# A change to a kernel

A Trainium2 kernel in Tile. Each change is traced through the code before it is run; then its result is given, and at the end why.

## The inputs

The reference program's inputs, by name, type and shape:

~~~text
L0_attn_x: float32 [1, 2048, 256]
L0_attn_W_qkv: float32 [256, 768]
L0_attn_W_o: float32 [256, 256]
L0_ffn_w_gate_up: float32 [2048, 256]
L0_ffn_w_proj: float32 [256, 1024]
L1_attn_Wq: float32 [256, 256]
L1_attn_bq: float32 [256]
L1_attn_Wk: float32 [256, 256]
L1_attn_bk: float32 [256]
L1_attn_Wv: float32 [256, 256]
L1_attn_bv: float32 [256]
L1_attn_Wo: float32 [256, 256]
L1_attn_bo: float32 [256]
L1_ffn_w_gate: float32 [256, 1024]
L1_ffn_w_up: float32 [256, 1024]
L1_ffn_w_down: float32 [1024, 256]
~~~

## The kernel

This version passes the check below. Parts that the changes do not touch are left out, as marked.

~~~python
from collections import deque
from contextlib import ExitStack
import ml_dtypes
import numpy as np
import concourse.bass as bass
import concourse.tile as tile
from concourse import mybir
from concourse._compat import with_exitstack
from concourse.masks import make_identity
F32 = mybir.dt.float32
BF16 = mybir.dt.bfloat16
AF = mybir.ActivationFunctionType
ALU = mybir.AluOpType
AX = mybir.AxisListType
PSUM = bass.MemoryType.PSUM
P = 128
S = 2048
E = 256
DC = E // P
H = 16
D = E // H
SLOT = 32
G = 4
F = 1024
FC = F // P
CH = 512
NCH = S // CH
T = CH // P
ORDER = (1, 2, 3, 0)
HALF = 64
MASK = -1.0e30
RB = D
RM = D + 1
@with_exitstack
def macaron_kernel(ctx: ExitStack, tc: tile.TileContext, a, out):
    nc = tc.nc
    cpool = ctx.enter_context(tc.tile_pool(name="const", bufs=1))
    wpool = ctx.enter_context(tc.tile_pool(name="weights", bufs=1))
    xpool = ctx.enter_context(tc.tile_pool(name="x", bufs=1))
    ps2 = ctx.enter_context(tc.tile_pool(name="ps2", bufs=2, space=PSUM))
    ps3 = ctx.enter_context(tc.tile_pool(name="ps3", bufs=3, space=PSUM))
    ps1 = ctx.enter_context(tc.tile_pool(name="ps1", bufs=1, space=PSUM))
    def ps_pair(name):
        return ps2.tile([P, 2, CH], F32, tag="pair", name=name)
    def ps_one(name):
        return ps3.tile([P, CH], F32, tag="one", name=name)
    def ps_acc(name):
        return ps1.tile([P, CH], F32, tag="acc", name=name)
# ... lines 49 to 58 left out
    xs = [xpool.tile([P, DC, CH], F32, tag=f"x{c}", name=f"x{c}") for c in range(NCH)]
    xns = [xpool.tile([P, DC, CH], F32, tag=f"xn{c}", name=f"xn{c}") for c in range(NCH)]
    def load_x(c, engine):
        engine.dma_start(
            out=xs[c], in_=a["xT"][:, c * CH : (c + 1) * CH].rearrange("(dc p) s -> p dc s", p=P)
        )
    ident = cpool.tile([P, P], F32, name="ident")
    make_identity(nc, ident)
    mask_w = cpool.tile([P, CH], BF16, name="mask_w")
# ... lines 68 to 72 left out
    half_m = cpool.tile([P, P], BF16, name="half_m")
# ... lines 74 to 76 left out
    mean_m = cpool.tile([P, P], F32, name="mean_m")
    nc.vector.memset(mean_m, 1.0 / E)
    ones_m = cpool.tile([P, P], F32, name="ones_m")
    nc.vector.memset(ones_m, 1.0)
    eps_ln = cpool.tile([P, 1], F32, name="eps_ln")
    nc.vector.memset(eps_ln, 1e-5)
    eps_rms = cpool.tile([P, 1], F32, name="eps_rms")
    nc.vector.memset(eps_rms, 4 * float(np.finfo(np.float32).eps))
    lpool = ctx.enter_context(tc.tile_pool(name="ln", bufs=1))
    ffn0_scope = ExitStack()
    w0pool = ffn0_scope.enter_context(tc.tile_pool(name="weights0", bufs=1, side="right"))
    wgu0 = w0pool.tile([P, DC, 2 * F], BF16, name="wgu0")
    wp0 = w0pool.tile([P, FC, E], BF16, name="wp0")
    slope4 = w0pool.tile([P, H], F32, name="slope4")
    base4 = w0pool.tile([P, NCH, H], F32, name="base4")
    alibi = w0pool.tile([P, H, T * NCH], F32, name="alibi")
    jcol = w0pool.tile([P, S // P], F32, name="jcol")
    block_of = w0pool.tile([P, P], BF16, name="block_of")
    later_block = w0pool.tile([P, P], BF16, name="later_block")
    raw_scope = ExitStack()
    rp = raw_scope.enter_context(tc.tile_pool(name="quant_raw", bufs=6))
    qp = raw_scope.enter_context(tc.tile_pool(name="quant", bufs=3))
    def quantize(i):
        if i < 4 * DC:
            n, dc = (0, 2, 1, 3)[i // DC], i % DC
            raw = rp.tile([P, 512], F32, tag="raw", name=f"raw{i}")
# ... lines 103 to 106 left out
        else:
            n = i - 4 * DC
            raw = rp.tile([P, 2, E], F32, tag="raw", name=f"raw{i}")
# ... lines 110 to 115 left out
        aw = qp.tile([P, 512], BF16, tag="aw", bufs=4, name=f"aw{i}")
        nc.scalar.activation(aw, raw, AF.Abs)
        sg = qp.tile([P, 512], BF16, tag="sg", bufs=4, name=f"sg{i}")
# ... lines 119 to 123 left out
        sc = qp.tile([P, 512], BF16, tag="sc", name=f"sc{i}")
        nc.vector.tensor_scalar(sc, ps, 1.0 / 64.0, 1e-8, ALU.mult, ALU.max)
        big = qp.tile([P, 512], BF16, tag="big", name=f"big{i}")
        nc.vector.scalar_tensor_tensor(big, sc, 257.0 / 512.0, aw, ALU.mult, ALU.is_lt)
        df = qp.tile([P, 512], BF16, tag="df", name=f"df{i}")
        nc.vector.tensor_tensor(df, sc, aw, ALU.subtract)
        q = qp.tile([P, 512], BF16, tag="q", name=f"q{i}")
        nc.vector.tensor_tensor(q, big, sg, ALU.mult)
        wh = qp.tile([P, 512], BF16, tag="wh", name=f"wh{i}")
# ... lines 133 to 135 left out
    def load_attn(layer):
        wqkv = wpool.tile([P, DC, 3 * E], F32, tag="wqkv", name=f"wqkv{layer}")
        nc.sync.dma_start(out=wqkv, in_=a[f"w_qkv{layer}"].rearrange("(dc p) f -> p dc f", p=P))
        wo = wpool.tile([P, G // 2, E], F32, tag="wo", name=f"wo{layer}")
        nc.sync.dma_start(out=wo, in_=a[f"w_o{layer}"].rearrange("(q p) d -> p q d", p=P))
        return wqkv, wo
    background = deque()
    held = deque()
    pending = [0] * NCH
    def draw(work):
        while work and next(work[0], "end") == "end":
            work.popleft()
    def pull():
        for work in list(background)[:2]:
            if next(work, "end") == "end":
                background.remove(work)
    def ready(c):
        while pending[c]:
            pull()
    def root(ps, eps, scale, name):
        tt = lpool.tile([P, CH // SLOT, SLOT], F32, tag="tt", name=f"tt_{name}")
        nc.vector.transpose(tt.rearrange("p b s -> p (b s)"), ps)
        r = lpool.tile([P, CH // SLOT], F32, tag="r", bufs=3, name=f"r_{name}")
        nc.scalar.activation(r, tt[:, :, 0], AF.Sqrt, bias=eps, scale=scale)
        return r
    def spread(r, pool, bufs, name):
        nc.vector.reciprocal(r, r)
        sd = pool.tile([P, CH], F32, tag="sd", bufs=bufs, name=f"sd_{name}")
        nc.vector.transpose(
            sd.rearrange("p (b s) -> p b s", s=SLOT),
            r.unsqueeze(2).to_broadcast([P, CH // SLOT, SLOT]),
        )
        return sd
    def high(t):
        t = t.bitcast(BF16)
        return t.rearrange(
            "p a (n two) -> p a n two" if len(t.shape) == 3 else "p (n two) -> p n two", two=2
        )[..., 1]
    def low(t):
        t = t.bitcast(BF16)
        return t.rearrange(
            "p a (n two) -> p a n two" if len(t.shape) == 3 else "p (n two) -> p n two", two=2
        )[..., 0]
    def split(c, hp, name):
        xn = xns[c]
        mid = hp.tile([P, DC, CH], F32, tag="xmid", bufs=2, name=f"xm_{name}")
        nc.vector.tensor_tensor(mid, xn, high(xn), ALU.subtract)
        nc.vector.tensor_tensor(low(xn), mid, high(mid), ALU.subtract)
        return high(xn), high(mid), low(xn)
    def layernorm(c, name):
        pending[c] += 1
        def pieces():
            x, xn = xs[c], xns[c]
            s = lpool.tile([P, CH], F32, tag="s", bufs=2, name=f"s_{name}")
            nc.gpsimd.tensor_tensor(s, x[:, 0, :], x[:, 1, :], ALU.add)
            yield
            yield
            pm = ps_one(f"pm_{name}")
            nc.tensor.matmul(pm, lhsT=mean_m, rhs=s, start=True, stop=True)
            xc = lpool.tile([P, DC, CH], F32, tag="xc", bufs=2, name=f"xc_{name}")
            nc.vector.tensor_tensor(
                xc, x, pm.unsqueeze(1).to_broadcast([P, DC, CH]), ALU.subtract
            )
            nc.scalar.activation(xn, xc, AF.Square)
            v = lpool.tile([P, CH], F32, tag="s", bufs=2, name=f"v_{name}")
            nc.gpsimd.tensor_tensor(v, xn[:, 0, :], xn[:, 1, :], ALU.add)
            yield
            yield
            pv = ps_one(f"pv_{name}")
            nc.tensor.matmul(pv, lhsT=mean_m, rhs=v, start=True, stop=True)
            r = root(pv, eps_ln, 1.0, f"ln_{name}")
            yield
            sd = spread(r, lpool, 2, f"ln_{name}")
            for dc in range(DC):
                nc.gpsimd.tensor_tensor(xn[:, dc, :], xc[:, dc, :], sd, ALU.mult)
            pending[c] -= 1
            yield
        return pieces()
    def gate_up(xn, wgu, f, name):
        pg = ps_pair(f"pg_{name}")
        for half in range(2):
            for dc in range(DC):
                nc.tensor.matmul(
                    pg[:, half, :],
                    lhsT=wgu[:, dc, half * F + f * P : half * F + (f + 1) * P],
                    rhs=xn[:, dc, :],
                    start=dc == 0,
                    stop=dc == DC - 1,
                )
        return pg
    def down(po, h, w, dc, fs):
        for f in fs:
            nc.tensor.matmul(
                po,
                lhsT=w[:, f, dc * P : (dc + 1) * P],
                rhs=h[:, f, :],
                start=f == 0,
                stop=f == FC - 1,
            )
# ... lines 235 to 247 left out
    def member(pg, to, hp, name):
        sl = hp.tile([P, CH], F32, tag="sl", bufs=2, name=f"sl_{name}")
        nc.scalar.activation(sl, pg[:, 0, :], AF.Silu)
        nc.vector.tensor_tensor(to, sl, pg[:, 1, :], ALU.mult)
    def steps0(c, xp, h, hp, name):
        ss = hp.tile([P, CH], F32, tag="ss", bufs=2, name=f"ss_{name}")
        mids = [hp.tile([P, 4, CH], F32, tag="hr", bufs=4, name=f"hm_{name}_{q}") for q in range(2)]
        def last_part(f):
            m = mids[f // 4][:, f % 4, :]
            nc.vector.tensor_tensor(low(h[:, f, :]), m, high(m), ALU.subtract)
        for f in range(FC):
# ... lines 259 to 263 left out
            else:
                sq = hp.tile([P, CH], F32, tag="sq", bufs=2, name=f"sq_{name}_{f}")
# ... lines 266 to 274 left out
    def tail0(c, ss, parts, hp, name):
# ... lines 276 to 281 left out
        for dc in range(DC):
# ... lines 283 to 292 left out
            y = hp.tile([P, CH], F32, tag="y", bufs=1, name=f"y_{name}_{dc}")
# ... lines 294 to 296 left out
    def steps1(c, h, hp, name, sparse):
        for q in range(FC // 4):
            hr = hp.tile([P, 4, CH], F32, tag="hr", bufs=4, name=f"hr_{name}_{q}")
            for r in range(4):
                f = 4 * q + r
                member(gate_up(xns[c], w1[0], f, f"{name}_{f}"), hr[:, r, :], hp, f"{name}_{f}")
                if r == 3:
                    sparse.append(sparsify(h[:, 4 * q : 4 * q + 4, :], hr, hp, f"{name}_{q}"))
                yield
    def sparsify(h, hr, hp, name):
        ab = h
        nc.scalar.activation(ab, hr, AF.Abs)
        ge = hp.tile([P, 6, CH], BF16, tag="ge", bufs=1, name=f"ge_{name}")
        at = 0
# ... lines 311 to 321 left out
        ct = hp.tile([P, 4, CH], BF16, tag="ct", bufs=2, name=f"ct_{name}")
# ... lines 323 to 337 left out
    def tail1(c, h, name, at_end):
        pos = [ps_acc(f"po_{name}_0"), ps_one(f"po_{name}_1")]
        for fs in (range(FC // 2), range(FC // 2, FC)) if at_end else (range(FC),):
            for dc in range(DC):
                down(pos[dc], h, w1[1], dc, fs)
                if fs[-1] == FC - 1:
                    nc.vector.scalar_tensor_tensor(
                        xs[c][:, dc, :], pos[dc], 0.5, xs[c][:, dc, :], ALU.mult, ALU.add
                    )
                yield
    def feed_forwards(stages):
        with tc.tile_pool(name=f"ffn_{stages[0][1]}", bufs=1) as hp:
            tail = None
            sparse = deque()
            xp = None
            for s, (kind, stage, order) in enumerate(stages):
                for at, c in enumerate(order):
                    ready(c)
                    name = f"{stage}_{c}"
                    h = hp.tile([P, FC, CH], F32, tag="h", bufs=2, name=f"h_{name}")
                    if kind == 0:
                        work = steps0(c, xp or split(c, hp, name), h, hp, name)
                        xp = None
                    else:
                        work = steps1(c, h, hp, name, sparse)
                    for f in range(FC):
                        next(work)
                        quantize_on()
                        pull()
                        if tail and f in tail[0]:
                            next(tail[1])
                            if f == tail[0][-1]:
                                tail[2]()
                                tail = None
                        draw(sparse)
                        quantize_on()
                        if kind == 0 and f >= FC - 2 and not xp and at + 1 < NCH:
                            b = order[at + 1]
                            if not pending[b]:
                                xp = split(b, hp, f"{stage}_{b}")
                    def done(c=c, s=s):
                        if s == len(stages) - 1:
                            ending(c, stages[s][1])
                        else:
                            background.append(layernorm(c, f"{stages[s + 1][1]}_{c}"))
                    if kind == 0:
                        try:
                            next(work)
                        except StopIteration as end:
                            tail = ((0, 1, 2, 3), tail0(c, *end.value, hp, name), done)
                    else:
                        last = s == len(stages) - 1 and c == order[-1]
                        tail = ((4, 5), tail1(c, h, name, last), done)
            for k, _ in enumerate(tail[1]):
                while k == 1 and sparse:
                    draw(sparse)
            tail[2]()
    def attention(layer, following):
        wqkv, wo = attn_w[layer]
        VW = D + 1
        with ExitStack() as st:
            kv = st.enter_context(tc.tile_pool(name=f"kv{layer}", bufs=1))
            ap = st.enter_context(tc.tile_pool(name=f"at{layer}", bufs=2))
            kT = [
                kv.tile([P, G, CH], F32, tag=f"kT{c}", name=f"kT{layer}_{c}") for c in range(NCH)
            ]
            va = [
                kv.tile([P, T, H * VW + SLOT - VW], F32, tag=f"va{c}", name=f"va{layer}_{c}")
                for c in range(NCH)
            ]
            qtok = [kv.tile([P, H, SLOT], F32, tag=f"qt{i}", name=f"qt{layer}_{i}") for i in range(2)]
            ktok = [kv.tile([P, H, SLOT], F32, tag=f"kt{i}", name=f"kt{layer}_{i}") for i in range(2)]
            more_q = [
                kv.tile([P, T, 4, SLOT], F32, tag=f"mq{i}", name=f"mq{layer}_{i}") for i in range(2)
            ]
            for i in range(2):
                nc.gpsimd.memset(ktok[i], 0.0)
                nc.gpsimd.memset(ktok[i][:, :, RM : RM + 1], 1.0)
            nc.gpsimd.memset(va[0], 1.0)
            for i in range(2):
                nc.gpsimd.memset(qtok[i], 0.0)
                if layer == 0:
                    nc.gpsimd.tensor_copy(qtok[i][:, :, RB], slope4)
            nc.gpsimd.memset(va[1], 1.0)
            for i in range(2):
                nc.gpsimd.memset(more_q[i], 0.0)
            nc.gpsimd.memset(va[2], 1.0)
            nc.gpsimd.memset(va[3], 1.0)
            acc = ps_acc(f"pav{layer}")
            qTs = {}
            qMs = {}
            zts = {}
            zs = {}
            def project(c, t, lo, hi):
                pp = ps_one(f"pp{layer}_{c}_{t}_{lo}")[:, 0 : hi - lo]
                for dc in range(DC):
                    nc.tensor.matmul(
                        pp,
                        lhsT=xns[c][:, dc, t * P : (t + 1) * P],
                        rhs=wqkv[:, dc, lo:hi],
                        start=dc == 0,
                        stop=dc == DC - 1,
                    )
                return pp
            def rotate(pp, lo, tt, to, name):
                raw = ap.tile([P, H, D], F32, tag="rr", bufs=2, name=f"rr{name}")
                nc.vector.tensor_tensor(
                    raw,
                    pp.rearrange("p (h d) -> p h d", d=D),
                    b_qkv[:, lo : lo + E].rearrange("p (h d) -> p h d", d=D),
                    ALU.add,
                )
                turned = ap.tile([P, H, D], F32, tag="rs", bufs=1, name=f"rs{name}")
                for o in range(2):
                    nc.gpsimd.tensor_tensor(
                        turned[:, :, o::2],
                        raw[:, :, 1 - o :: 2],
                        sin_t[:, tt, o::2].unsqueeze(1).to_broadcast([P, H, D // 2]),
                        ALU.mult,
                    )
                nc.vector.tensor_tensor(
                    raw, raw, cos_t[:, tt, :].unsqueeze(1).to_broadcast([P, H, D]), ALU.mult
                )
                nc.gpsimd.tensor_tensor(to, raw, turned, ALU.add)
            def turn(tok, to, name):
                pt = ps_one(f"pt{name}").rearrange("p (g s) -> p g s", g=G)
                for g in range(G):
                    nc.tensor.transpose(
                        pt[:, g, :],
                        tok[:, 4 * g : 4 * g + 4, :].rearrange("p h s -> p (h s)"),
                        ident,
                    )
                nc.scalar.copy(to, pt)
            def prep_kv(c):
                ready(c)
                for t in range(T):
                    tt = c * T + t
                    kt = ktok[tt % 2]
                    pp = project(c, t, E, 3 * E)
                    vs = va[c][:, t, 0 : H * VW].rearrange("p (h d) -> p h d", d=VW)[:, :, 0:D]
                    pv = pp[:, E : 2 * E].rearrange("p (h d) -> p h d", d=D)
                    if layer == 0:
                        nc.gpsimd.tensor_copy(
                            kt[:, :, RB], jcol[:, tt : tt + 1].to_broadcast([P, H])
                        )
                        nc.scalar.copy(
                            kt[:, :, 0:D], pp[:, 0:E].rearrange("p (h d) -> p h d", d=D)
                        )
                        nc.scalar.copy(vs, pv)
                    else:
                        rotate(pp[:, 0:E], E, tt, kt[:, :, 0:D], f"k{tt}")
                        nc.vector.tensor_tensor(
                            vs,
                            pv,
                            b_qkv[:, 2 * E :].rearrange("p (h d) -> p h d", d=D),
                            ALU.add,
                        )
                    yield
                    if t > 0:
                        turn(ktok[(tt - 1) % 2], kT[c][:, :, (t - 1) * P : t * P], f"k{layer}_{tt - 1}")
                        yield
                turn(kt, kT[c][:, :, (T - 1) * P :], f"k{layer}_{tt}")
                done.add(("kv", c))
                yield
            def prep_q(c):
                ready(c)
                qT = ap.tile([P, G, CH], F32, tag="qT", bufs=2, name=f"qT{layer}_{c}")
                qTs[c] = qT
                for t in range(T):
                    tt = c * T + t
                    qt = qtok[tt % 2]
                    pp = project(c, t, 0, E)
                    if layer == 0:
                        nc.scalar.copy(qt[:, :, 0:D], pp.rearrange("p (h d) -> p h d", d=D))
                    else:
                        rotate(pp, 0, tt, qt[:, :, 0:D], f"q{tt}")
                    yield
                    if t > 0:
                        turn(qtok[(tt - 1) % 2], qT[:, :, (t - 1) * P : t * P], f"q{layer}_{tt - 1}")
                        yield
                turn(qt, qT[:, :, (T - 1) * P :], f"q{layer}_{tt}")
                done.add(("q", c))
                yield
            mxs = {}
            def mx_unit(n, t, kc, slots):
                c, g = divmod(n, G)
                if n not in mxs:
                    mxs[n] = ap.tile([P, T, 4, NCH], F32, tag="mx", name=f"mx{layer}_{n}")
                mx = mxs[n]
                w = (t + 1) * P if kc == c else CH
                for hh in slots:
                    r0 = hh * SLOT
                    pq = ps_one(f"pq{layer}_{n}_{t}_{kc}_{hh}")[:, 0:w]
                    for m in range(0, P, HALF):
                        nc.tensor.matmul(
                            pq[m : m + HALF, :],
                            lhsT=qTs[c][r0 : r0 + SLOT, g, t * P + m : t * P + m + HALF],
                            rhs=kT[kc][r0 : r0 + SLOT, g, 0:w],
                            start=True,
                            stop=True,
                        )
                    to = mx[:, t, hh, kc : kc + 1]
                    if kc < c:
                        nc.vector.tensor_reduce(to, pq, AX.X, ALU.max)
                    else:
                        junk = ap.tile(
                            [P, CH], BF16, tag="junk", bufs=1, name=f"jk{layer}_{n}_{t}_{hh}"
                        )
                        nc.vector.tensor_tensor_reduce(
                            out=junk[:, 0:w],
                            in0=pq,
                            in1=mask_w[:, CH - w : CH],
                            scale=1.0,
                            scalar=MASK,
                            op0=ALU.add,
                            op1=ALU.max,
                            accum_out=to,
                        )
            def mx_end(n, k):
                c, g = divmod(n, G)
                hs = slice(4 * g, 4 * g + 4)
                mq = more_q[k % 2]
                neg = ap.tile([P, T, 4], F32, tag="neg", name=f"neg{layer}_{n}")
                nc.vector.tensor_reduce(
                    neg, mxs.pop(n)[:, :, :, 0 : c + 1], AX.X, ALU.max, negate=True
                )
                if layer == 0:
                    nc.gpsimd.tensor_tensor(
                        mq[:, :, :, RM],
                        neg,
                        base4[:, c, hs].unsqueeze(1).to_broadcast([P, T, 4]),
                        ALU.add,
                    )
                    nc.gpsimd.tensor_scalar(
                        mq[:, :, :, RB],
                        slope4[:, hs].unsqueeze(1).to_broadcast([P, T, 4]),
                        -1.0,
                        None,
                        ALU.mult,
                    )
                else:
                    nc.gpsimd.tensor_copy(mq[:, :, :, RM], neg)
            def mx_turn(n, k):
                c, g = divmod(n, G)
                pt = ps_one(f"ptm{layer}_{n}")
                for t in range(T):
                    nc.tensor.transpose(
                        pt[:, t * P : (t + 1) * P],
                        more_q[k % 2][:, t, :, :].rearrange("p h s -> p (h s)"),
                        ident,
                    )
                qM = ap.tile([P, CH], F32, tag="qM", bufs=2, name=f"qM{layer}_{n}")
                nc.vector.tensor_tensor(qM, pt, qTs[c][:, g, :], ALU.add)
                qMs[n] = qM
            def st_pair(n, kb, hp):
                c, g = divmod(n, G)
                kc, t = divmod(kb, T)
                lo = t * P if kc == c else 0
                ps = ps_pair(f"pst{layer}_{n}_{kb}_{hp}")
                for i in range(2):
                    r0 = (2 * hp + i) * SLOT
                    for m in range(0, P, HALF):
                        nc.tensor.matmul(
                            ps[m : m + HALF, i, lo:CH],
                            lhsT=kT[kc][r0 : r0 + SLOT, g, t * P + m : t * P + m + HALF],
                            rhs=qMs[n][r0 : r0 + SLOT, lo:CH],
                            start=True,
                            stop=not (layer == 0 and kc == c),
                        )
                return ps
            def exp_pair(n, kb, hp, ps):
                c, g = divmod(n, G)
                kc, t = divmod(kb, T)
                lo = t * P if kc == c else 0
                if layer == 0 and kc == c:
                    for i in range(2):
                        r0 = (2 * hp + i) * SLOT
                        for m in range(0, P, HALF):
                            nc.tensor.matmul(
                                ps[m : m + HALF, i, lo : lo + P],
                                lhsT=block_of[r0 : r0 + SLOT, m : m + HALF],
                                rhs=later_block[r0 : r0 + SLOT, :],
                                start=False,
                                stop=True,
                            )
                pT = ap.tile([P, 2, CH], F32, tag="pT", bufs=5, name=f"pT{layer}_{n}_{kb}_{hp}")
                if layer == 0:
                    off = kb - c * T + (NCH - 1) * T
                    for i in range(2):
                        h = 4 * g + 2 * hp + i
                        nc.scalar.activation(
                            pT[:, i, lo:CH],
                            ps[:, i, lo:CH],
                            AF.Exp,
                            bias=alibi[:, h, off : off + 1],
                            scale=0.25,
                        )
                else:
                    nc.scalar.activation(pT[:, :, lo:CH], ps[:, :, lo:CH], AF.Exp, scale=0.25)
                if kc == c:
                    nc.gpsimd.affine_select(
                        out=pT[:, :, lo : lo + P],
                        in_=pT[:, :, lo : lo + P],
                        compare_op=ALU.is_ge,
                        fill=0.0,
                        base=0,
                        pattern=[[0, 2], [1, P]],
                        channel_multiplier=-1,
                    )
                return pT
            def av_part(n, kb, pTs, part):
                c, g = divmod(n, G)
                kc, t = divmod(kb, T)
                lo = t * P if kc == c else 0
                mid = (lo + CH) // 2 if CH - lo > CH // 2 else CH
                a, b = ((lo, mid), (mid, CH))[part]
                if a < b:
                    for hh in range(4):
                        v0 = (4 * g + hh) * VW
                        nc.tensor.matmul(
                            acc[hh * SLOT : (hh + 1) * SLOT, a:b],
                            lhsT=va[kc][:, t, v0 : v0 + SLOT],
                            rhs=pTs[hh // 2][:, hh % 2, a:b],
                            start=kb == 0 and part == 0,
                            stop=kb == (c + 1) * T - 1,
                            skip_group_check=True,
                        )
                if part == 0 and kc == c:
                    divide(n, t)
            def divide(n, t):
                c, g = divmod(n, G)
                q, r = divmod(g, 2)
                if (c, q) not in zts:
                    zts[c, q] = ap.tile(
                        [P, CH // SLOT, SLOT], F32, tag="zt", name=f"zt{layer}_{c}_{q}"
                    )
                yt = ap.tile([P, P // SLOT, SLOT], F32, tag="yt", bufs=3, name=f"yt{layer}_{n}_{t}")
# ... lines 675 to 677 left out
                rd = ap.tile([P, P // SLOT], F32, tag="rd", bufs=3, name=f"rd{layer}_{n}_{t}")
# ... lines 679 to 685 left out
            def turn_back(c, q):
                if q == 0:
                    zs[c] = ap.tile([P, G // 2, CH], F32, tag="z", bufs=1, name=f"z{layer}_{c}")
                nc.vector.transpose(zs[c][:, q, :], zts.pop((c, q)).rearrange("p b s -> p (b s)"))
# ... lines 690 to 715 left out
            LEAD = 3
            maxima = {}
            def put(slot, k, t, kc):
                maxima.setdefault(max(slot, -1), []).append((groups[k], k, t, kc))
            c0 = ORDER[0]
# ... lines 721 to 735 left out
            now = [0]
            def at(steps, fn, *args):
                later.append((now[0] + steps, fn, args))
            def run_due(all_of=False):
                while True:
                    due = [x for x in later if all_of or x[0] <= now[0]]
                    if not due:
                        return
                    later.remove(due[0])
                    due[0][1](*due[0][2])
            done = set()
            preps = deque()
            def step():
                draw(preps)
            def need(*what):
                while what not in done:
                    assert preps, what
                    step()
            left = {}
            for units in maxima.values():
                for u in units:
                    left[u[0]] = left.get(u[0], 0) + 1
            def mx_next(unit, heads):
                n, k, t, kc = unit
                need("q", n // G)
                need("kv", kc)
                mx_unit(n, t, kc, heads)
                if 3 in heads:
                    left[n] -= 1
                    if not left[n]:
                        mx_end(n, k)
                        at(1, mx_turn, n, k)
            preps.extend((prep_kv(0), prep_q(c0)))
            need("q", c0)
            preps.extend(prep_kv(c) for c in range(1, c0 + 1))
            for unit in maxima[-1]:
# ... lines 772 to 777 left out
            last = None
            def turned(n):
                if n % 2 == 1:
                    c, q = divmod(n // 2, G // 2)
                    at(2, turn_back, c, q)
                    if q == G // 2 - 1:
                        for dc in range(DC):
                            at(3 + dc, output, c, dc)
            for i, (n, kb) in enumerate(slots):
                c = n // G
                if kb == 0 and n % G == 0:
                    j = ORDER.index(c) + 1
                    if j < NCH:
                        if ORDER[j] > c:
                            preps.append(prep_kv(ORDER[j]))
                        preps.append(prep_q(ORDER[j]))
                if n not in qMs:
                    run_due(all_of=True)
                units = maxima.get(i, [])
                pTs = [None, None]
                ps = st_pair(n, kb, 1)
                if units:
                    mx_next(units[0], (0, 1))
                pTs[1] = exp_pair(n, kb, 1, ps)
                if last:
                    av_part(*last, 0)
# ... lines 804 to 806 left out
                pTs[0] = exp_pair(n, kb, 0, ps)
                if last:
                    av_part(*last, 1)
                    if last[0] != n:
# ... lines 811 to 826 left out
    def ending(c, stage):
        if stage == "f3":
            nc.sync.dma_start(
                out=out[:, c * CH : (c + 1) * CH].rearrange("(dc p) s -> p dc s", p=P), in_=xs[c]
            )
        else:
            background.append(layernorm(c, f"after_{stage}_{c}"))
    def quantizer():
        tiles = [quantize(i) for i in range(6 * DC)]
        for i in range(3):
            next(tiles[i])
        for i, q in enumerate(tiles):
            next(q)
            if i + 3 < len(tiles):
                next(tiles[i + 3])
            yield
            next(q)
            yield
    quants = quantizer()
    def quantize_on():
        next(quants, None)
    load_x(0, nc.scalar)
    begin = layernorm(0, "f0_0")
    for k in range(6):
        next(begin)
        if k in (0, 2, 4, 5):
            next(quants)
            next(quants)
    for c in range(1, NCH):
        load_x(c, nc.scalar)
        background.append(layernorm(c, f"f0_{c}"))
    for t, k in (
        (slope4, "slope4"), (base4, "base4"), (alibi, "alibi"), (jcol, "jcol"),
        (block_of, "block_of"), (later_block, "later_block"),
    ):
        nc.gpsimd.dma_start(out=t, in_=a[k])
    attn_w = {0: load_attn(0)}
    w1 = None
    feed_forwards([(0, "f0", range(NCH))])
    raw_scope.close()
    attention(0, "f1")
    attn_w[1] = load_attn(1)
    w1pool = ctx.enter_context(tc.tile_pool(name="weights1", bufs=1))
    wgu1 = w1pool.tile([P, DC, 2 * F], F32, name="wgu1")
    nc.sync.dma_start(out=wgu1, in_=a["w_gu1"].rearrange("(dc p) f -> p dc f", p=P))
    wd1 = w1pool.tile([P, FC, E], F32, name="wd1")
    nc.sync.dma_start(out=wd1, in_=a["w_d1"].rearrange("(fc p) d -> p fc d", p=P))
    w1 = (wgu1, wd1)
    cos_t = w1pool.tile([P, S // P, D], F32, name="cos_t")
    sin_t = w1pool.tile([P, S // P, D], F32, name="sin_t")
    b_qkv = w1pool.tile([P, 3 * E], F32, name="b_qkv")
    b_o = w1pool.tile([P, DC], F32, name="b_o")
    for t, k in ((cos_t, "cos"), (sin_t, "sin"), (b_qkv, "b_qkv1"), (b_o, "b_o1")):
        nc.sync.dma_start(out=t, in_=a[k])
    feed_forwards([(0, "f1", ORDER), (1, "f2", (1, 2, 0, 3))])
    ffn0_scope.close()
    attention(1, "f3")
    feed_forwards([(1, "f3", ORDER)])
def _constants():
    f32 = np.float32
    slopes = (2.0 ** (-8.0 / np.arange(1, H + 1))).astype(f32)
# ... lines 888 to 892 left out
    angles = np.arange(S, dtype=f32)[:, None] * theta[None, :]
    sign = np.tile(np.array([-1.0, 1.0], f32), D // 2)
    b = np.arange(P)[:, None] % SLOT
    block = np.arange(P)[None, :] // SLOT
    block_of = (b == block).astype(ml_dtypes.bfloat16)
    later_block = np.where((b > block) & (b < P // SLOT), f32(MASK), f32(0))
    def by_tile(v):
        return np.ascontiguousarray(v.reshape(S // P, P, D).transpose(1, 0, 2))
    return {
        "block_of": block_of,
        "later_block": later_block.astype(ml_dtypes.bfloat16),
        "slope4": np.tile(4 * slopes, (P, 1)),
        "base4": np.tile((4 * slopes)[None, :] * base[:, None], (P, 1, 1)),
        "alibi": np.ascontiguousarray(slopes[None, :, None] * rel),
        "jcol": np.ascontiguousarray(np.arange(S, dtype=f32).reshape(S // P, P).T),
        "cos": by_tile(np.cos(angles)),
        "sin": by_tile(np.sin(angles) * sign),
    }
def _pairs(w):
    return w.reshape(G // 2, 2, 4, D, -1).transpose(0, 2, 1, 3, 4).reshape(H * D, -1)
def kernel(**inputs):
    import concourse.bacc as _bacc
# ... lines 915 to 918 left out
    def grouped(w):
        return w.reshape(FC // 4, P, 4, -1).transpose(0, 2, 1, 3).reshape(F, -1)
    arrays = {
# ... lines 922 to 929 left out
        "w_d1": grouped(v["L1_ffn_w_down"]),
        "w_qkv1": np.concatenate(
            [v["L1_attn_Wq"].T, v["L1_attn_Wk"].T, v["L1_attn_Wv"].T], axis=1
        ),
        "b_qkv1": np.tile(
            np.concatenate([v["L1_attn_bq"], v["L1_attn_bk"], v["L1_attn_bv"]]), (P, 1)
        ),
        "w_o1": _pairs(v["L1_attn_Wo"].T),
        "b_o1": v["L1_attn_bo"].reshape(DC, P).T,
    }
    arrays.update(_constants())
    arrays = {f"in_{k}": np.ascontiguousarray(x) for k, x in arrays.items()}
    nc = _bacc.Bacc("TRN2", target_bir_lowering=False, num_devices=1)
    args = {
        k[3:]: nc.dram_tensor(k, x.shape, _mybir.dt.from_np(x.dtype), kind="ExternalInput").ap()
        for k, x in arrays.items()
    }
    out = nc.dram_tensor("out_dram", (E, S), F32, kind="ExternalOutput").ap()
# ... lines 948 to 952 left out
~~~

## The check

Each version is built for the chip and then run in the instruction-level simulator with its race detector on. The run must end, and the outputs must be finite and agree with the reference within bounds. A version can fail by a data race, a semaphore race, a deadlock, NaN or inf, wrong values, a read of memory that it has not written, or a refusal by the build. The simulator fills memory that was never written with NaN and refuses most reads of bytes that still belong to an earlier tile. Tile gives a tile its slot at its first write; tiles of one tag take their slots in the order in which the code first writes them, while other ready work may be reordered; a deadlock over slots is found when the kernel is built. The race detector takes semaphore waits and drains, with what follows from them, as order. Queue order serves between TensorE's matmuls and transposes, except in the row-tile case below; on another engine it does not order a compute instruction's write after an earlier compute instruction's read, whatever the distance. It also counts as data races, when nothing orders them, two engines on one PSUM bank and 32-partition quadrant, reads included; two matmuls from different row tiles of one tiling mode into one bank and quadrant; and two Pool instructions in which different Q7 cores both read or both write the same 16 partitions, the cores being counted from each operand's start partition. A wait on an engine's compute instruction covers its earlier compute instructions. Most reads of SBUF or PSUM bytes last written under another tensor's name are refused, padding included.

## Change 1, to the kernel above

~~~diff
--- before.py
+++ after.py
@@ -90,7 +90,6 @@
     slope4 = w0pool.tile([P, H], F32, name="slope4")
     base4 = w0pool.tile([P, NCH, H], F32, name="base4")
     alibi = w0pool.tile([P, H, T * NCH], F32, name="alibi")
-    jcol = w0pool.tile([P, S // P], F32, name="jcol")
     block_of = w0pool.tile([P, P], BF16, name="block_of")
     later_block = w0pool.tile([P, P], BF16, name="later_block")
     raw_scope = ExitStack()
@@ -405,119 +404,112 @@
                 kv.tile([P, T, H * VW + SLOT - VW], F32, tag=f"va{c}", name=f"va{layer}_{c}")
                 for c in range(NCH)
             ]
-            qtok = [kv.tile([P, H, SLOT], F32, tag=f"qt{i}", name=f"qt{layer}_{i}") for i in range(2)]
-            ktok = [kv.tile([P, H, SLOT], F32, tag=f"kt{i}", name=f"kt{layer}_{i}") for i in range(2)]
+            qTs = [kv.tile([P, G, CH], F32, tag=f"qT{i}", name=f"qT{layer}_{i}") for i in range(2)]
             more_q = [
                 kv.tile([P, T, 4, SLOT], F32, tag=f"mq{i}", name=f"mq{layer}_{i}") for i in range(2)
             ]
-            for i in range(2):
-                nc.gpsimd.memset(ktok[i], 0.0)
-                nc.gpsimd.memset(ktok[i][:, :, RM : RM + 1], 1.0)
-            nc.gpsimd.memset(va[0], 1.0)
-            for i in range(2):
-                nc.gpsimd.memset(qtok[i], 0.0)
-                if layer == 0:
-                    nc.gpsimd.tensor_copy(qtok[i][:, :, RB], slope4)
-            nc.gpsimd.memset(va[1], 1.0)
-            for i in range(2):
-                nc.gpsimd.memset(more_q[i], 0.0)
+            for i in range(NCH):
+                (nc.vector if i < 2 else nc.gpsimd).memset(kT[i], 0.0)
+                if i < 2:
+                    (nc.gpsimd if i else nc.vector).memset(qTs[i], 0.0)
+                for s in range(4):
+                    nc.sync.dma_start(
+                        out=kT[i][s * SLOT + RB : s * SLOT + RM + 1, :, :],
+                        in_=a["k_rows"][:, i * CH : (i + 1) * CH]
+                        .unsqueeze(1)
+                        .to_broadcast([2, G, CH]),
+                    )
+                    if layer == 0 and i < 2:
+                        nc.sync.dma_start(
+                            out=qTs[i][s * SLOT + RB : s * SLOT + RB + 1, :, :],
+                            in_=a["q_rows"][s : s + 1, :, :],
+                        )
+                if i < 2:
+                    nc.gpsimd.memset(va[i], 1.0)
+                    nc.gpsimd.memset(more_q[i], 0.0)
             nc.gpsimd.memset(va[2], 1.0)
             nc.gpsimd.memset(va[3], 1.0)
             acc = ps_acc(f"pav{layer}")
-            qTs = {}
             qMs = {}
+            def q_of(c):
+                return qTs[ORDER.index(c) % 2]
             zts = {}
             zs = {}
-            def project(c, t, lo, hi):
-                pp = ps_one(f"pp{layer}_{c}_{t}_{lo}")[:, 0 : hi - lo]
-                for dc in range(DC):
-                    nc.tensor.matmul(
-                        pp,
-                        lhsT=xns[c][:, dc, t * P : (t + 1) * P],
-                        rhs=wqkv[:, dc, lo:hi],
-                        start=dc == 0,
-                        stop=dc == DC - 1,
-                    )
-                return pp
-            def rotate(pp, lo, tt, to, name):
-                raw = ap.tile([P, H, D], F32, tag="rr", bufs=2, name=f"rr{name}")
-                nc.vector.tensor_tensor(
-                    raw,
-                    pp.rearrange("p (h d) -> p h d", d=D),
-                    b_qkv[:, lo : lo + E].rearrange("p (h d) -> p h d", d=D),
-                    ALU.add,
-                )
-                turned = ap.tile([P, H, D], F32, tag="rs", bufs=1, name=f"rs{name}")
-                for o in range(2):
-                    nc.gpsimd.tensor_tensor(
-                        turned[:, :, o::2],
-                        raw[:, :, 1 - o :: 2],
-                        sin_t[:, tt, o::2].unsqueeze(1).to_broadcast([P, H, D // 2]),
-                        ALU.mult,
-                    )
-                nc.vector.tensor_tensor(
-                    raw, raw, cos_t[:, tt, :].unsqueeze(1).to_broadcast([P, H, D]), ALU.mult
-                )
-                nc.gpsimd.tensor_tensor(to, raw, turned, ALU.add)
-            def turn(tok, to, name):
-                pt = ps_one(f"pt{name}").rearrange("p (g s) -> p g s", g=G)
-                for g in range(G):
-                    nc.tensor.transpose(
-                        pt[:, g, :],
-                        tok[:, 4 * g : 4 * g + 4, :].rearrange("p h s -> p (h s)"),
-                        ident,
-                    )
-                nc.scalar.copy(to, pt)
-            def prep_kv(c):
+            def prep_qk(c, what, to):
                 ready(c)
-                for t in range(T):
-                    tt = c * T + t
-                    kt = ktok[tt % 2]
-                    pp = project(c, t, E, 3 * E)
-                    vs = va[c][:, t, 0 : H * VW].rearrange("p (h d) -> p h d", d=VW)[:, :, 0:D]
-                    pv = pp[:, E : 2 * E].rearrange("p (h d) -> p h d", d=D)
+                at = 0 if what == "q" else DC
+                dn = ap.tile([P, DC, CH], F32, tag="dn", bufs=2, name=f"dn{layer}_{what}{c}")
+                for i in range(DC):
+                    pp = ps_one(f"pp{layer}_{what}{c}_{i}")
+                    for dc in range(DC):
+                        nc.tensor.matmul(
+                            pp,
+                            lhsT=wqkv[:, dc, (at + i) * P : (at + i + 1) * P],
+                            rhs=xns[c][:, dc, :],
+                            start=dc == 0,
+                            stop=dc == DC - 1,
+                        )
                     if layer == 0:
-                        nc.gpsimd.tensor_copy(
-                            kt[:, :, RB], jcol[:, tt : tt + 1].to_broadcast([P, H])
-                        )
-                        nc.scalar.copy(
-                            kt[:, :, 0:D], pp[:, 0:E].rearrange("p (h d) -> p h d", d=D)
-                        )
-                        nc.scalar.copy(vs, pv)
+                        nc.scalar.copy(dn[:, i, :], pp)
                     else:
-                        rotate(pp[:, 0:E], E, tt, kt[:, :, 0:D], f"k{tt}")
-                        nc.vector.tensor_tensor(
-                            vs,
-                            pv,
-                            b_qkv[:, 2 * E :].rearrange("p (h d) -> p h d", d=D),
-                            ALU.add,
-                        )
+                        nc.scalar.activation(
+                            dn[:, i, :], pp, AF.Identity, bias=b_qk[:, at + i : at + i + 1]
+                        )
+                    if i == 0:
+                        yield
+                if layer == 1:
+                    sw = ap.tile([P, DC, CH], F32, tag="sw", bufs=1, name=f"sw_{what}{c}")
+                    for o in range(2):
+                        nc.sync.dma_start(out=sw[o::2, :, :], in_=dn[1 - o :: 2, :, :])
+                    if turns.get("of") != c:
+                        turns["of"] = c
+                        turns["cs"] = ap.tile(
+                            [P, 2, CH], F32, tag="cs", bufs=1, name=f"cs_{what}{c}"
+                        )
+                        nc.sync.dma_start(
+                            out=turns["cs"], in_=a["cos_sin"][:, :, c * CH : (c + 1) * CH]
+                        )
+                    cs = turns["cs"]
                     yield
-                    if t > 0:
-                        turn(ktok[(tt - 1) % 2], kT[c][:, :, (t - 1) * P : t * P], f"k{layer}_{tt - 1}")
-                        yield
-                turn(kt, kT[c][:, :, (T - 1) * P :], f"k{layer}_{tt}")
-                done.add(("kv", c))
+                    nc.vector.tensor_tensor(
+                        dn, dn, cs[:, 0:1, :].to_broadcast([P, DC, CH]), ALU.mult
+                    )
+                    for i in range(DC):
+                        nc.gpsimd.tensor_tensor(sw[:, i, :], sw[:, i, :], cs[:, 1, :], ALU.mult)
+                    yield
+                    nc.vector.tensor_tensor(dn, dn, sw, ALU.add)
+                for u in range(P // D):
+                    b, s = divmod(u, 4)
+                    nc.sync.dma_start(
+                        out=to[s * SLOT : s * SLOT + D, b::2, :], in_=dn[u * D : (u + 1) * D, :, :]
+                    )
+                done.add((what, c))
                 yield
-            def prep_q(c):
+            def prep_v(c):
                 ready(c)
-                qT = ap.tile([P, G, CH], F32, tag="qT", bufs=2, name=f"qT{layer}_{c}")
-                qTs[c] = qT
-                for t in range(T):
-                    tt = c * T + t
-                    qt = qtok[tt % 2]
-                    pp = project(c, t, 0, E)
-                    if layer == 0:
-                        nc.scalar.copy(qt[:, :, 0:D], pp.rearrange("p (h d) -> p h d", d=D))
-                    else:
-                        rotate(pp, 0, tt, qt[:, :, 0:D], f"q{tt}")
+                for t in range(0, T, 2):
+                    pp = ps_one(f"pv{layer}_{c}_{t}").rearrange("p (t f) -> p t f", t=2)
+                    for i in range(2):
+                        for dc in range(DC):
+                            nc.tensor.matmul(
+                                pp[:, i, :],
+                                lhsT=xns[c][:, dc, (t + i) * P : (t + i + 1) * P],
+                                rhs=wqkv[:, dc, 2 * E : 3 * E],
+                                start=dc == 0,
+                                stop=dc == DC - 1,
+                            )
+                    for i in range(2):
+                        vs = va[c][:, t + i, 0 : H * VW].rearrange("p (h d) -> p h d", d=VW)[:, :, 0:D]
+                        pv = pp[:, i, :].rearrange("p (h d) -> p h d", d=D)
+                        if layer == 0:
+                            nc.scalar.copy(vs, pv)
+                        else:
+                            nc.vector.tensor_tensor(
+                                vs, pv, b_v.rearrange("p (h d) -> p h d", d=D), ALU.add
+                            )
+                    if t + 2 == T:
+                        done.add(("v", c))
                     yield
-                    if t > 0:
-                        turn(qtok[(tt - 1) % 2], qT[:, :, (t - 1) * P : t * P], f"q{layer}_{tt - 1}")
-                        yield
-                turn(qt, qT[:, :, (T - 1) * P :], f"q{layer}_{tt}")
-                done.add(("q", c))
-                yield
             mxs = {}
             def mx_unit(n, t, kc, slots):
                 c, g = divmod(n, G)
@@ -531,7 +523,7 @@
                     for m in range(0, P, HALF):
                         nc.tensor.matmul(
                             pq[m : m + HALF, :],
-                            lhsT=qTs[c][r0 : r0 + SLOT, g, t * P + m : t * P + m + HALF],
+                            lhsT=q_of(c)[r0 : r0 + SLOT, g, t * P + m : t * P + m + HALF],
                             rhs=kT[kc][r0 : r0 + SLOT, g, 0:w],
                             start=True,
                             stop=True,
@@ -587,7 +579,7 @@
                         ident,
                     )
                 qM = ap.tile([P, CH], F32, tag="qM", bufs=2, name=f"qM{layer}_{n}")
-                nc.vector.tensor_tensor(qM, pt, qTs[c][:, g, :], ALU.add)
+                nc.vector.tensor_tensor(qM, pt, q_of(c)[:, g, :], ALU.add)
                 qMs[n] = qM
             def st_pair(n, kb, hp):
                 c, g = divmod(n, G)
@@ -744,6 +736,7 @@
                     later.remove(due[0])
                     due[0][1](*due[0][2])
             done = set()
+            turns = {}
             preps = deque()
             def step():
                 draw(preps)
@@ -758,16 +751,21 @@
             def mx_next(unit, heads):
                 n, k, t, kc = unit
                 need("q", n // G)
-                need("kv", kc)
+                need("k", kc)
                 mx_unit(n, t, kc, heads)
                 if 3 in heads:
                     left[n] -= 1
                     if not left[n]:
                         mx_end(n, k)
                         at(1, mx_turn, n, k)
-            preps.extend((prep_kv(0), prep_q(c0)))
+            def prep_k(c):
+                return prep_qk(c, "k", kT[c])
+            def prep_q(c):
+                return prep_qk(c, "q", q_of(c))
+            preps.extend((prep_k(0), prep_q(c0)))
             need("q", c0)
-            preps.extend(prep_kv(c) for c in range(1, c0 + 1))
+            preps.extend(prep_k(c) for c in range(1, c0 + 1))
+            preps.extend(prep_v(c) for c in range(c0 + 1))
             for unit in maxima[-1]:
                 step()
                 step()
@@ -789,8 +787,10 @@
                     j = ORDER.index(c) + 1
                     if j < NCH:
                         if ORDER[j] > c:
-                            preps.append(prep_kv(ORDER[j]))
+                            preps.append(prep_k(ORDER[j]))
                         preps.append(prep_q(ORDER[j]))
+                        if ORDER[j] > c:
+                            preps.append(prep_v(ORDER[j]))
                 if n not in qMs:
                     run_due(all_of=True)
                 units = maxima.get(i, [])
@@ -800,6 +800,7 @@
                     mx_next(units[0], (0, 1))
                 pTs[1] = exp_pair(n, kb, 1, ps)
                 if last:
+                    need("v", last[1] // T)
                     av_part(*last, 0)
                 ps = st_pair(n, kb, 0)
                 if units:
@@ -856,7 +857,7 @@
         load_x(c, nc.scalar)
         background.append(layernorm(c, f"f0_{c}"))
     for t, k in (
-        (slope4, "slope4"), (base4, "base4"), (alibi, "alibi"), (jcol, "jcol"),
+        (slope4, "slope4"), (base4, "base4"), (alibi, "alibi"),
         (block_of, "block_of"), (later_block, "later_block"),
     ):
         nc.gpsimd.dma_start(out=t, in_=a[k])
@@ -872,11 +873,10 @@
     wd1 = w1pool.tile([P, FC, E], F32, name="wd1")
     nc.sync.dma_start(out=wd1, in_=a["w_d1"].rearrange("(fc p) d -> p fc d", p=P))
     w1 = (wgu1, wd1)
-    cos_t = w1pool.tile([P, S // P, D], F32, name="cos_t")
-    sin_t = w1pool.tile([P, S // P, D], F32, name="sin_t")
-    b_qkv = w1pool.tile([P, 3 * E], F32, name="b_qkv")
+    b_qk = w1pool.tile([P, 2 * DC], F32, name="b_qk")
+    b_v = w1pool.tile([P, E], F32, name="b_v")
     b_o = w1pool.tile([P, DC], F32, name="b_o")
-    for t, k in ((cos_t, "cos"), (sin_t, "sin"), (b_qkv, "b_qkv1"), (b_o, "b_o1")):
+    for t, k in ((b_qk, "b_qk1"), (b_v, "b_v1"), (b_o, "b_o1")):
         nc.sync.dma_start(out=t, in_=a[k])
     feed_forwards([(0, "f1", ORDER), (1, "f2", (1, 2, 0, 3))])
     ffn0_scope.close()
@@ -896,17 +896,15 @@
     block = np.arange(P)[None, :] // SLOT
     block_of = (b == block).astype(ml_dtypes.bfloat16)
     later_block = np.where((b > block) & (b < P // SLOT), f32(MASK), f32(0))
-    def by_tile(v):
-        return np.ascontiguousarray(v.reshape(S // P, P, D).transpose(1, 0, 2))
     return {
         "block_of": block_of,
         "later_block": later_block.astype(ml_dtypes.bfloat16),
         "slope4": np.tile(4 * slopes, (P, 1)),
         "base4": np.tile((4 * slopes)[None, :] * base[:, None], (P, 1, 1)),
         "alibi": np.ascontiguousarray(slopes[None, :, None] * rel),
-        "jcol": np.ascontiguousarray(np.arange(S, dtype=f32).reshape(S // P, P).T),
-        "cos": by_tile(np.cos(angles)),
-        "sin": by_tile(np.sin(angles) * sign),
+        "k_rows": np.stack([np.arange(S), np.ones(S)]).astype(f32),
+        "q_rows": np.tile(4 * slopes.reshape(G, 4).T[:, :, None], (1, 1, CH)),
+        "cos_sin": np.tile(np.stack([np.cos(angles).T, (np.sin(angles) * sign).T], 1), (P // D, 1, 1)),
     }
 def _pairs(w):
     return w.reshape(G // 2, 2, 4, D, -1).transpose(0, 2, 1, 3, 4).reshape(H * D, -1)
@@ -931,9 +929,8 @@
         "w_qkv1": np.concatenate(
             [v["L1_attn_Wq"].T, v["L1_attn_Wk"].T, v["L1_attn_Wv"].T], axis=1
         ),
-        "b_qkv1": np.tile(
-            np.concatenate([v["L1_attn_bq"], v["L1_attn_bk"], v["L1_attn_bv"]]), (P, 1)
-        ),
+        "b_qk1": np.concatenate([v["L1_attn_bq"], v["L1_attn_bk"]]).reshape(2 * DC, P).T,
+        "b_v1": np.tile(v["L1_attn_bv"], (P, 1)),
         "w_o1": _pairs(v["L1_attn_Wo"].T),
         "b_o1": v["L1_attn_bo"].reshape(DC, P).T,
     }
~~~

### Trace

1. The diff, in order.
 - `jcol` is dropped from `w0pool`.
 - `kv` pool: `qtok`/`ktok` go. `qTs` becomes two `[P, G, CH]` F32 tiles (tags qT0, qT1). `kT`/`qTs` are zeroed by memset, and DMAs fill rows RB and RM.
 - `project`, `rotate`, `turn` and `prep_kv` are replaced by `prep_qk` (tags dn, sw, cs; PSUM tag one) and `prep_v` (PSUM tag one).
 - `mx_unit` and `mx_turn` read `q_of(c)`.
 - `turns = {}` is added. The done keys become "k", "v", "q". `prep_k`/`prep_q` wrap `prep_qk`, and `need("v", ...)` precedes `av_part`.
 - Weights: `b_qk`, `b_v` replace `b_qkv`, `cos_t`, `sin_t`.
 - Host: `k_rows`, `q_rows`, `cos_sin`, `b_qk1`, `b_v1`.

2. Rows of kT. The old transpose put head 4g+hh, column s, at partition hh*32+s, group g. The new one writes `to[s * SLOT : s * SLOT + D, b::2, :]` from `dn[u * D : (u + 1) * D, :, :]`. Feature chunk i holds heads 8i..8i+7, so u is head 8i+u.
 - u=0: b=0, s=0, so partitions 0..15, groups 0 and 2: heads 0 and 8.
 - u=5: b=1, s=1, so partitions 32..47, groups 1 and 3: heads 5 and 13.
 - u=7: partitions 96..111, groups 1 and 3: heads 7 and 15.
 All match 4g+hh. Both sides are [16, 2, 512].

3. Extra rows. RB=16 and RM=17. `kT[i][s*SLOT+16 : s*SLOT+18]` takes `k_rows` (arange, ones) as [2,4,512], the source repeating over g, which a DMA source may do. `q_rows` is `(4*slopes).reshape(4,4).T`, so entry [s,g] is 4*slope of head 4g+s, landing at row s*32+16. In layer 1, does row RB = j in kT disturb scores? The q row stays 0 from the memset and `more_q` row RB is 0, so the product is 0. Rows 18..31 are zero in both operands. In layer 0, `more_q` RB is -slope4 and is added to +slope4 as before. RM of q is 0 and of k is 1, as before.

4. Is any row read unwritten or out of order? Each kT tile is memset whole before its row DMAs, in the same attention call and under its own name. The later data DMAs touch rows 0..15 only. Tile derives the waits from these accesses. The Pool memsets start at partition 0 over all partitions, so one Q7 core keeps the same partitions. Loop: i=0 DVE/DVE, i=1 DVE/Pool, i=2 and 3 Pool for kT; qTs only for i<2.

5. Projection. `lhsT=wqkv[:, dc, (at+i)*P : ...]` is [128,128] and `rhs=xns[c][:, dc, :]` is [128,512]; the output is 512 fp32, one bank. at=0 for q gives columns 0..255, at=2 for k gives 256..511. The bias table is `[bq, bk]` reshaped (4,128).T, so column at+i holds the bias of exactly those features. A [128,1] ScalarE bias is an ordinary operand. The w_qkv0 column order is in unseen lines but was used as q, k, v before.

6. Rotation. Old: out[d] = raw[d]*cos[d] + raw[partner]*sin[d]. New: `sw[o::2] = dn[1 - o :: 2]`. For o=0 partitions 0,2,..126 take 1,3,..127; for o=1 the reverse, so all 128 are written. A partner never leaves a 16-row head. Is a partition step of 2 legal? The one-row step is demanded of compute engines; here only a DMA uses it, and through dim 0, where the Trainium skill's DMA page says the DGE takes the partition. `cos_sin` is [16,2,S] tiled 8 times, so row p holds d = p mod 16. `sign` is already in the sine. cs slice [P,2,512] matches.

7. Order around dn. The swap DMAs read dn, then DVE multiplies dn in place, then Pool multiplies sw in place, then DVE adds. Each is a tracked RAW or WAR on a tile. DVE's two SBUF inputs both start at partition 0, so no differing quadrants arise. The final eight DMAs read dn after the add.

8. Could cs be stale, or its single slot lock? `draw(preps)` advances only the front generator, so one `prep_qk` runs to its end before the next. Layer 1 order: k0 allocates cs (of=0); q1 allocates (of=1); k1 reuses cs_q1; k2 allocates and q2 reuses; k3 allocates and q3 reuses; q0 allocates. Each new first write waits only for readers traced earlier. dn with two slots: k1's first write waits for k0's output DMAs, also earlier. No cycle appears.

9. qTs reuse. ORDER (1,2,3,0) gives buffers 0,1,0,1. `prep_q(3)` is appended when chunk 2 starts and overwrites chunk 1's q. Remaining readers of chunk 1's q? `mx_unit` and `mx_turn` for n in 4..7 precede their own slots, which `if n not in qMs: run_due(all_of=True)` enforces; st_pair reads only qMs. So all are traced earlier. `prep_q(0)` on buffer 1 at chunk 3 start is the same case. Row RB and the zero rows survive because only rows 0..15 are rewritten.

10. Waits removed with `("kv", c)`. kT: every group of chunk c has maxima over kc up to c, each calling `need("k", kc)`, before mx_turn and hence before st_pair. va: `need("v", last[1] // T)` stands before part 0; part 1 uses the same `last`. First trip: last=(4,0), so v0, queued initially. Middle: chunk 2, kb=8, so v2, queued at chunk 2's start. The final av_part is in left-out lines, but its block is kc=0, done long before. The assert on preps finds work in each case.

11. Could delayed `prep_v(c)` read xns[c] after the next layernorm rewrote it? That norm follows the output of chunk c, which follows av blocks with kc=c, which need v(c). Closed. `at` is a local in `prep_qk`, so the function `at` is untouched; `turns` exists before the first `next`.

12. prep_v puts two groups in one bank: `pp[:, 0, :]` completes dc=0,1, then `pp[:, 1, :]` starts. The second start clears bits, not data, and group 0 accumulates no more, so per the Trainium skill's PSUM page the values stay. Both matmuls use all rows, so no row-tile conflict. `vs` is [128,16,16] against the same `pv` shape and `b_v` view.

13. Space at attention(1), bytes per partition, padded to 32.
 - const 2880; weights 8192; x 32768; ln 18624: 62464.
 - w1: 16384+8192+32+1024+32 = 25664, running 88128.
 - kv: kT 32768, va 4*4608=18432, qT 16384, mq 4096 = 71680, running 159808.
 - ap: dn 8192, sw 4096, cs 4096, mx 512, junk 1024, neg 128, qM 4096, pT 20480, zt 4096, yt 1536, rd 96, z 4096 = 52448, total 212256.
 The limit is 224-16, about 208 KiB or about 212,800, leaving about 550. The old sum by the same count is 211200. Tiles in left-out lines cannot be counted, and `output` is unseen. The printed lines fit, though narrowly.

14. Layer 0 space: removed 8192+16384, added 16384+8192, minus jcol. Even, and with no sw or cs.

15. Weighing. No printed line gives a fault. The riskiest new access is the reuse of qTs[0] by q3's DMAs, closed by qMs being complete before chunk 2 starts. The main remaining doubt is the margin of about 550 bytes, then the stepped partition DMA. The forecast is that the version passes.

Verdict before the run: it passes the check (chance of passing: 77 in 100).

### Result

The version passed the check. It also gave the right result on a Trainium2 chip.

## Why change 1 passed

A near version deadlocked:

~~~text
DeadlockException: Deadlock detected!
Tile cs_q1_11236 (needed by I-11237, InstDMACopy from kernel.py::466) is waiting for a slot of tag 'cs' of pool 'at1' (bufs=1); all of that tag's slots are held by cs_k0_11210.
Tile sw_k1_11259 (needed by I-11260, InstDMACopy from kernel.py::463) is waiting for a slot of tag 'sw' of pool 'at1' (bufs=1); all of that tag's slots are held by sw_q1_11233.
If the tiles on a line above must be live at the same time, raise bufs= for their tag or give some of them another tag.
  line 942, in kernel: with _tile.TileContext(nc) as tc:
~~~

From that version to this one:

~~~diff
--- before.py
+++ after.py
@@ -462,10 +462,13 @@
                     for o in range(2):
                         nc.sync.dma_start(out=sw[o::2, :, :], in_=dn[1 - o :: 2, :, :])
-                    if c not in turns:
-                        turns[c] = ap.tile([P, 2, CH], F32, tag="cs", bufs=1, name=f"cs_{what}{c}")
+                    if turns.get("of") != c:
+                        turns["of"] = c
+                        turns["cs"] = ap.tile(
+                            [P, 2, CH], F32, tag="cs", bufs=1, name=f"cs_{what}{c}"
+                        )
                         nc.sync.dma_start(
-                            out=turns[c], in_=a["cos_sin"][:, :, c * CH : (c + 1) * CH]
-                        )
-                    cs = turns[c]
+                            out=turns["cs"], in_=a["cos_sin"][:, :, c * CH : (c + 1) * CH]
+                        )
+                    cs = turns["cs"]
                     yield
                     nc.vector.tensor_tensor(
~~~

The easiest break is the single slot of tag `cs`. `preps` runs front first, so layer 1 asks for the table in the order k0, q1, k1, k2, q2, k3, q3, q0. `if turns.get("of") != c:` compares only with the last chunk, so five tiles are made, by k0, q1, k2, k3 and q0. k1, q2 and q3 reuse the newest one. At q0 `turns["of"]` is 3, so a new tile is loaded, and every reader of an earlier tile precedes its successor's first write.

The near version kept `turns[c]` for good. With `if c not in turns` its q0 takes k0's tile again, long after q1 needed the only slot. cs_k0 cannot be released until q0 has read it, and q0 comes after q1. The message shows this: cs_q1 waits while cs_k0 holds the slot. sw_q1 is then held too, because its multiply needs `cs[:, 1, :]`, so sw_k1 waits behind it. That the late reader is q0 follows from the code; the message names only holders and waiters.

The deciding rule comes from the message and the check's slot rule: with `bufs=1`, a tile's last reader must not depend on a later tile of its tag.

The trace in hindsight. The forecast was right. Step 8 decided it: it lists the `cs` allocations as k0, q1, k2, k3, q0 with k1, q2, q3 reusing, and the new tile at q0 is exactly what the near version lacked. One clause of step 10 is false: `prep_v(2)` is not queued at chunk 2's start but at chunk 1's, where `ORDER[j]` is 2; chunk 2's start queues `prep_v(3)`. The conclusion stands, since v2 is queued even earlier than the step says. Recounted, step 13 gives 62464 + 25664 + 71680 + 52448 = 212256 of about 212,800, about 550 left, and 211200 for the old kernel. Steps 10 and 11 lean partly on left-out lines, for the final `av_part` and for `output`. The pass settles the space margin, and the pass with the chip run supports the partition-stepped swap DMA and the reuse of `qTs`. Step 15 ranked that reuse above the `cs` slot, though the near run shows the slot to be where a small edit broke it.

To carry over. When a change caches a tile of a `bufs=1` tag in a Python dictionary, list every request in queue order and check that none returns to an older tile after a newer one of that tag has been written.
